# A change to a kernel

A Trainium2 kernel in raw Bass. Each change is traced through the code before it is run; then its result is given, and at the end why.

## The inputs

From the reference program:

~~~python
kernel_name = 'mk_seq_postln_d4_jaxref_r8_19e0b3'
~~~

The reference program's inputs, by name, type and shape:

~~~text
L0_attn_x: float32 [16, 256, 128]
L0_attn_Wq: float32 [6, 128, 128]
L0_attn_bq: float32 [6, 128]
L0_attn_Wk: float32 [6, 128, 128]
L0_attn_bk: float32 [6, 128]
L0_attn_Wv: float32 [6, 128, 128]
L0_attn_bv: float32 [6, 128]
L0_attn_Wo: float32 [6, 128, 128]
L0_attn_bo: float32 [6, 128]
L0_attn_W1: float32 [6, 128, 512]
L0_attn_b1: float32 [6, 512]
L0_attn_W2: float32 [6, 512, 128]
L0_attn_b2: float32 [6, 128]
L0_attn_ln1_g: float32 [6, 128]
L0_attn_ln1_b: float32 [6, 128]
L0_attn_ln2_g: float32 [6, 128]
L0_attn_ln2_b: float32 [6, 128]
L0_attn_lnf_g: float32 [128]
L0_attn_lnf_b: float32 [128]
L0_ffn_shared_w1: float32 [512, 128]
L0_ffn_shared_w2: float32 [128, 512]
L0_ffn_experts_w1: float32 [8, 512, 128]
L0_ffn_experts_w2: float32 [8, 128, 512]
L0_ffn_gate_w: float32 [8, 128]
L1_attn_p20_decay_log: float32 [64]
L1_attn_p20_theta: float32 [64]
L1_attn_ctrl_W: float32 [128, 544]
L1_attn_ctrl_b: float32 [544]
L1_attn_p20c_W: float32 [128, 384]
L1_attn_qconv_w: float32 [128, 4]
L1_attn_kconv_w: float32 [128, 4]
L1_attn_vconv_w: float32 [128, 4]
L1_attn_mnorm_scale: float32 [8]
L1_attn_vnorm_scale: float32 [128]
L1_attn_ramp_logit: float32 [128]
L1_attn_out_W: float32 [256, 128]
L1_attn_out_b: float32 [128]
L1_ffn_w_gate: float32 [352, 128]
L1_ffn_w_up: float32 [352, 128]
L1_ffn_w_down: float32 [128, 352]
L2_attn_Wq: float32 [128, 128]
L2_attn_bq: float32 [128]
L2_attn_Wk: float32 [128, 32]
L2_attn_bk: float32 [32]
L2_attn_Wv: float32 [128, 32]
L2_attn_bv: float32 [32]
L2_attn_Wc: float32 [32, 64]
L2_attn_We: float32 [64, 32]
L2_attn_Wo: float32 [128, 128]
L2_attn_bo: float32 [128]
L2_attn_gamma: float32 [128]
L2_attn_beta: float32 [128]
L2_ffn_w1_w: float32 [512, 128]
L2_ffn_w1_s: float32 [512]
L2_ffn_w2_w: float32 [512, 128]
L2_ffn_w2_s: float32 [512]
L2_ffn_h1_w: float32 [512, 512]
L2_ffn_h1_s: float32 [512]
L2_ffn_h2_w: float32 [512, 512]
L2_ffn_h2_s: float32 [512]
L2_ffn_w3_w: float32 [128, 512]
L2_ffn_w3_s: float32 [128]
L3_attn_Wq: float32 [128, 128]
L3_attn_Wk: float32 [128, 128]
L3_attn_Wv: float32 [128, 128]
L3_attn_Wo: float32 [128, 128]
L3_ffn_w_freq_real: float32 [128, 128]
L3_ffn_w_freq_imag: float32 [128, 128]
L3_ffn_bias: float32 [128]
~~~

## The kernel

This version passes the check below. Parts that the changes do not touch are left out, as marked.

~~~python
from contextlib import ExitStack
import numpy as np
import concourse.bass as bass
from concourse import mybir
ALU = mybir.AluOpType
ACT = mybir.ActivationFunctionType
AX_X = mybir.AxisListType.X
F32 = mybir.dt.float32
BF16 = mybir.dt.bfloat16
U32 = mybir.dt.uint32
P = 128
SEQS, S, D = 16, 256, 128
TOKENS = SEQS * S
GROUP = 512
GROUPS = TOKENS // GROUP
TILES = GROUP // P
# ... lines 17 to 26 left out
        last = nc_v(c).bn_stats(c.stats[:, t, :], rows[:, t, :])
# ... lines 28 to 31 left out
        last = nc_v(c).bn_aggr(c.meanvar[:, t, :], c.stats[:, t, :])
# ... lines 33 to 35 left out
def norm_apply(c, dve, nth, rows):
    dve.wait_ge(c.s_rstd, nth + 1)
    for t in range(TILES):
        last = nc_v(c).tensor_scalar(c.normed[:, t, :], rows[:, t, :], c.meanvar[:, t, 0:1], c.rstd[:, t:t + 1],
                                     ALU.subtract, ALU.mult)
    last.then_inc(c.s_normed, 1)
# ... lines 42 to 46 left out
def norm_tensor(c, pe, nth):
    pe.wait_ge(c.s_done, nth + 1)
    pe.wait_ge(c.s_normed, nth + 1)
    for t in range(TILES):
        last = c.nc.tensor.transpose(c.turned[:, t * P:(t + 1) * P], c.normed[:, t, :], c.ident[:])
    last.then_inc(c.s_turned, 1)
def norm_scalar(c, act, nth, at, gain=None, bias=None):
    act.wait_ge(c.s_turned, nth + 1)
    if gain is None:
        c.nc.scalar.activation(c.H[:, at], c.turned[:], ACT.Copy).then_inc(c.s_done, 1)
    else:
        c.nc.scalar.activation(c.H[:, at], c.turned[:], ACT.Identity, bias=bias, scale=gain).then_inc(c.s_done, 1)
def fetch_group(c, pool, nth, i):
    pool.wait_ge(c.s_done, nth + 1)
# ... lines 61 to 76 left out
        bank = c.bank
# ... lines 78 to 97 left out
            with pe.Fori(0, GROUPS) as i:
                pe.wait_ge(c.s_cur, i + (base + 1))
                for t in range(TILES):
                    nc.tensor.matmul(bank[4][:, t * P:(t + 1) * P], c.cur[:, t * P:(t + 1) * P], mix[:], start=True, stop=False)
                    last = nc.tensor.matmul(bank[4][:, t * P:(t + 1) * P], c.ones[0:1, 0:P], W["bias"][0:1], start=False, stop=True)
                last.then_inc(s_rows, 1)
                norm_tensor(c, pe, i + base)
        @block.vector
        def _(dve):
            dve.wait_ge(s_a, 1)
            nc.vector.tensor_copy(freq_t[:, 0, :], bank[1][:, 0:P])
            nc.vector.tensor_copy(freq_t[:, 1, :], bank[2][:, 0:P]).then_inc(s_at, 1)
            dve.wait_ge(s_m, 1)
            nc.vector.tensor_tensor(mix[:], bank[3][:, 0:P], c.ident[:], ALU.add).then_inc(s_mix, 1)
            rows = bank[4][:].rearrange("p (t d) -> p t d", t=TILES)
            with dve.Fori(0, GROUPS) as i:
                norm_vector(c, dve, i + base, rows, (s_rows, i + 1))
        @block.scalar
        def _(act):
            with act.Fori(0, GROUPS) as i:
                norm_scalar(c, act, i + base, ds(i * GROUP, GROUP))
    return base + GROUPS
HEADS, HD, HT = 16, 8, 4
VW = HD + 1
SEQ_G = GROUP // S
JT = S // P
LAYERS = 6
FAR = 2.0 ** 48
BITS = 8
PIECES = 9 * HD
KEYED = PIECES + BITS
SCORED = KEYED + 3
FILLS = 12
SLOTS = 4
def _bit_rows():
    bits = ((np.arange(S)[None, :] >> np.arange(BITS)[:, None]) & 1).astype(np.float32)
    q = np.tile(bits * -FAR, (1, HEADS))
    k = np.concatenate([np.tile(bits, (1, HEADS)), -np.ones((3, HEADS * S), np.float32)])
    short = lambda a: (np.ascontiguousarray(a, np.float32).view(np.uint32) >> 16).astype(np.uint16)
    return {"q_bits": short(q), "k_bits": short(k)}
class Chain:
    def __init__(self, c, sb, sem, tag, rows=None, normed=None):
        self.c = c
        self.rows = sb(tag + "rows", [P, TILES, D]) if rows is None else rows
        self.stats, self.meanvar = sb(tag + "stats", [P, TILES, 6]), sb(tag + "meanvar", [P, TILES, 2])
        self.vareps, self.rstd = sb(tag + "vareps", [P, TILES]), sb(tag + "rstd", [P, TILES])
        self.normed = sb(tag + "normed", [P, TILES, D]) if normed is None else normed
        self.s_rows, self.s_moved = sem(tag + "rows_ready"), sem(tag + "rows_moved")
        self.s_stats, self.s_meanvar, self.s_vareps = sem(tag + "stats_ready"), sem(tag + "meanvar_ready"), sem(tag + "vareps_ready")
        self.s_rstd, self.s_normed = sem(tag + "rstd_ready"), sem(tag + "normed_ready")
        self.s_turned, self.s_done = sem(tag + "turned_ready"), sem(tag + "group_done")
    def move(self, act, n, bank):
        act.wait_ge(self.s_rows, n + 1)
        self.c.nc.scalar.activation(self.rows[:].rearrange("p t d -> p (t d)"), bank, ACT.Copy).then_inc(self.s_moved, 1)
    def statistics(self, dve, n):
        V = self.c.nc.vector
        dve.wait_ge(self.s_moved, n + 1)
        for t in range(TILES):
            last = V.bn_stats(self.stats[:, t, :], self.rows[:, t, :])
        last.then_inc(self.s_stats, 1)
        dve.wait_ge(self.s_stats, n + 1)
        V.memset(self.c.scratch[:], 0.0)
        for t in range(TILES):
            last = V.bn_aggr(self.meanvar[:, t, :], self.stats[:, t, :])
        last.then_inc(self.s_meanvar, 1)
        dve.wait_ge(self.s_meanvar, n + 1)
        V.tensor_scalar(self.vareps[:], self.meanvar[:, :, 1], 1e-5, None, ALU.add).then_inc(self.s_vareps, 1)
# ... lines 165 to 176 stand in the diff
            last = self.c.nc.tensor.transpose(bank[:, t * P:(t + 1) * P], self.normed[:, t, :], self.c.ident)
        last.then_inc(self.s_turned, 1)
    def back(self, act, n, bank, at, gain, bias):
        act.wait_ge(self.s_turned, n + 1)
        self.c.nc.scalar.activation(self.c.H[:, at], bank, ACT.Identity, bias=bias, scale=gain).then_inc(self.s_done, 1)
def encoder(c, base):
    nc = c.nc
    with ExitStack() as ctx:
        own = []
        def sem(n):
            own.append(nc.alloc_semaphore(name="enc_" + n))
            return own[-1]
        def sb(n, shape, dt=F32): return ctx.enter_context(nc.sbuf_tensor("enc_" + n, shape, dt))
        W = load_stage(c, ctx, "s1")
        LQ, LR = load_stage(c, ctx, "layerq0"), load_stage(c, ctx, "layerr0")
        qs, ks = sb("qs", [P, SLOTS, HEADS, S], BF16), sb("ks", [P, SLOTS, HEADS, S], BF16)
        pieces = sb("pieces", [P, 2, 2, 3, GROUP], BF16)
        rest = sb("rest", [P, 2, GROUP])
        v = sb("v", [P, SLOTS, JT, HEADS, 32])
        mx = sb("mx", [P, 2, JT * HEADS])
        top, left = sb("top", [P, 2, JT * HEADS]), sb("left", [P, JT * HEADS])
        cut = sb("cut", [P, JT, P], BF16)
        turned_max = sb("turned_max", [3 * HEADS, S], BF16)
        fallen = sb("fallen", [P, 2, JT * HEADS])
        e = sb("e", [P, 2, HT * (S + P)])
        no = sb("no", [P, 1])
        o_t = sb("o_t", [P, HT, S])
        masked = sb("masked", [P, 2, JT * HEADS, VW])
        num, rec = sb("num", [P, 2, JT, HEADS // 2, VW]), sb("rec", [P, 2, JT, HEADS // 2])
        att, att_t = sb("att", [P, TILES, D]), sb("att_t", [P, GROUP])
        held = sb("held", [P, 2, 2, GROUP])
        hidden = sb("hidden", [P, 2, 4, GROUP])
        N1, N2 = Chain(c, sb, sem, "n1_"), Chain(c, sb, sem, "n2_")
        s_init, s_zero, s_rows_in = sem("init"), sem("zeroed"), sem("bit_rows_loaded")
        s_proj, s_high, s_rest, s_mid, s_low = sem("proj_ready"), sem("high_ready"), sem("rest_ready"), sem("mid_ready"), sem("low_ready")
        s_stored, s_loaded = [sem(f"pieces_stored{i}") for i in range(2)], [sem(f"pieces_loaded{i}") for i in range(SLOTS)]
        s_vp, s_v = sem("vproj_ready"), sem("v_moved")
        s_p1, s_mx = sem("scores_ready"), sem("max_taken")
        s_top, s_cut0, s_left0, s_cut1, s_cut2 = sem("floored"), sem("max_high"), sem("max_rest"), sem("max_mid"), sem("max_low")
        s_nm, s_nmm, s_nms, s_nml = sem("max_turned"), sem("max_moved"), sem("max_stored"), [sem(f"max_loaded{i}") for i in range(2)]
        s_fallen, s_u, s_masked = sem("fallen_ready"), sem("masked_sum_ready"), sem("masked_scaled")
        s_p2, s_e, s_pv = sem("scores_t_ready"), sem("exp_ready"), sem("pv_ready")
        s_ot, s_o, s_num, s_rec, s_att = sem("sums_moved"), sem("sums_turned"), sem("num_ready"), sem("rec_ready"), sem("att_ready")
        s_att_t, s_att_tm = sem("att_turned"), sem("att_t_moved")
        s_held = [sem("held1"), sem("held2")]
        s_h, s_g = sem("hidden_ready"), sem("gelu_ready")
        s_x0, s_inner, s_sum = sem("x0_loaded"), sem("inner_ready"), sem("sum_ready")
        bank = c.bank
        misc = bank[5]
        p1 = [bank[0], bank[1]]
        p2 = [c.psum[:, 1024:2048].rearrange("p (g q) -> p g q", g=4), bank[4].rearrange("p (g q) -> p g q", g=4)]
        o = [bank[6].rearrange("p (t q) -> p t q", t=2), bank[7].rearrange("p (t q) -> p t q", t=2)]
        up_bank, down_bank = [bank[2], bank[3], bank[4], bank[6]], bank[7]
        x0 = ks[:].rearrange("p a h q -> p (a h q)")[:, 0:2 * TOKENS].bitcast(F32)
        spare = lambda i: qs[:].rearrange("p a h q -> p (a h q)")[:, 2 * i * GROUP:2 * (i + 1) * GROUP].bitcast(F32)
        tiled = lambda a: a.rearrange("p (t d) -> p t d", t=TILES)
        N3 = Chain(c, sb, sem, "n3_", tiled(spare(0)), tiled(spare(1)))
        N4 = Chain(c, sb, sem, "n4_", tiled(spare(2)), tiled(spare(3)))
        inner, both = spare(4), spare(5)
        grp = lambda g: slice(g * GROUP, (g + 1) * GROUP)
        zero = W["zero"].rearrange("p (c q) -> p c q", c=JT)
        e_of = lambda T, ch: (e[:, T % 2, 0:HT * S].rearrange("p (g q) -> p g q", g=4), e[:, T % 2, HT * S:].rearrange("p (g q) -> p g q", g=4))[ch]
        def at(layer, per, k, nxt=0):
            return layer * per + (nxt * per + k)
        ctx.callback(nc.all_engine_barrier)
        ctx.callback(nc.clear_and_free_semaphores, own)
        def load(eng, layer, nxt, u):
            g, slot = u // SEQ_G, u % SLOTS
            eng.wait_ge(s_stored[g % 2], at(layer, 512, 128 * (g // 2 + 1), nxt))
            for b in range(3):
                rows = slice(3 * HD * b, 3 * HD * (b + 1))
                eng.dma_start(qs[rows, slot].rearrange("p h q -> p (h q)"),
                             c.params["q_pieces"][g, u % 2].rearrange("a (d h) c -> (a d) (h c)", h=HEADS)).then_inc(s_loaded[slot], 16)
                eng.dma_start(ks[rows, slot].rearrange("p h q -> p (h q)"),
                             c.params["k_pieces"][g, u % 2, b:b + 3].rearrange("a (d h) c -> (a d) (h c)", h=HEADS)).then_inc(s_loaded[slot], 16)
        block = ctx.enter_context(nc.Block())
        @block.sync
        def _(sp):
            W.start(sp)
            sp.dma_start(LQ.sb[:], c.params["layerq"][0]).then_inc(LQ.sem, 16)
            sp.dma_start(LR.sb[:], c.params["layerr"][0]).then_inc(LR.sem, 16)
# ... lines 258 to 277 left out
            def first(layer, nxt):
                store(layer, nxt, 0)
                load(sp, layer, nxt, 0)
                load(sp, layer, nxt, 1)
                store(layer, nxt, 1)
                load(sp, layer, nxt, 2)
                row_of_maxima(layer, nxt, 0)
            def attend(layer, last):
# ... lines 286 to 290 left out
                if not last:
                    sp.dma_start(LQ.sb[:], c.params["layerq"][1:][ds(layer, 1)].rearrange("l p w -> p (l w)")).then_inc(LQ.sem, 16)
                    first(layer, 1)
                    sp.wait_ge(N2.s_done, at(layer, GROUPS, 2 * GROUPS))
                    sp.dma_start(LR.sb[:], c.params["layerr"][1:][ds(layer, 1)].rearrange("l p w -> p (l w)")).then_inc(LR.sem, 16)
# ... lines 296 to 302 left out
        def _(pool):
# ... lines 304 to 327 left out
            def hold(layer, half, g):
                if half == 0:
                    pool.wait_ge(LR.sem, at(layer, 16, 16))
                    pool.wait_ge(N2.s_done, at(layer, GROUPS, g + 1))
                else:
                    pool.wait_ge(N1.s_done, at(layer, GROUPS, g + 1))
                if g >= 2:
                    pool.wait_ge((N1, N2)[half].s_rows, at(layer, GROUPS, g - 1))
                bias = (LR["bo"], LR["b2"])[half]
# ... lines 337 to 361 left out
            def attend(layer, last):
                for u in range(SEQS):
# ... lines 364 to 372 left out
                    elif m:
# ... lines 374 to 376 left out
                for g in range(GROUPS):
                    if g:
                        N2.root(pool, at(layer, GROUPS, g - 1))
# ... lines 380 to 389 left out
                N2.root(pool, at(layer, GROUPS, GROUPS - 1))
# ... lines 391 to 397 left out
        def _(pe):
            T_ = nc.tensor
            def project(layer, nxt, g, w, b):
                pe.wait_ge(LQ.sem, at(layer, 16, 16, nxt))
                pe.wait_ge(N2.s_done, at(layer, GROUPS, g + 1, nxt))
# ... lines 403 to 408 left out
            def fill(layer, nxt, u, f):
# ... lines 410 to 414 left out
                elif f == 0:
# ... lines 416 to 463 left out
                        last = T_.transpose(bank[6 + half][:, a:a + P], o_t[:, 2 * half + tt, j * P:(j + 1) * P], c.ident)
                last.then_inc(s_o, 1)
            def turn_att(layer, g, b):
                pe.wait_ge(s_att, at(layer, 32, 4 * (g + 1)))
                for t in range(TILES):
                    last = T_.transpose(b[:, t * P:(t + 1) * P], att[:, t, :], c.ident)
                last.then_inc(s_att_t, 1)
            def att_rows(layer, g, b):
                pe.wait_ge(s_att_tm, at(layer, GROUPS, g + 1))
                pe.wait_ge(s_held[0], at(layer, GROUPS, g + 1))
                for t in range(TILES):
                    sl = slice(t * P, (t + 1) * P)
                    T_.matmul(b[:, sl], att_t[:, sl], LR["wo"], start=True, stop=False)
                    last = T_.matmul(b[:, sl], held[:, 0, g % 2, sl], c.ident, start=False, stop=True)
                last.then_inc(N1.s_rows, 1)
            def up(layer, g):
                pe.wait_ge(N1.s_done, at(layer, GROUPS, g + 1))
                for f in range(4):
                    if g:
                        pe.wait_ge(s_g, at(layer, 4 * GROUPS, 4 * (g - 1) + f + 1))
                    elif f < 3:
                        pe.wait_ge(s_e, at(layer, 128, 127 + f // 2))
                    else:
                        pe.wait_ge(s_num, at(layer, 32, 31))
                    T_.matmul(up_bank[f], LR["w1"][:, f * P:(f + 1) * P], c.H[:, grp(g)], start=True, stop=True).then_inc(s_h, 1)
            def down(layer, g):
                pe.wait_ge(s_held[1], at(layer, GROUPS, g + 1))
                if g:
                    pe.wait_ge(N2.s_moved, at(layer, GROUPS, g))
                else:
                    pe.wait_ge(s_num, at(layer, 32, 32))
                for t in range(TILES):
                    sl = slice(t * P, (t + 1) * P)
                    T_.matmul(down_bank[:, sl], held[:, 1, g % 2, sl], c.ident, start=True, stop=False)
                    for f in range(4):
                        if t == 0:
                            pe.wait_ge(s_g, at(layer, 4 * GROUPS, 4 * g + f + 1))
                        last = T_.matmul(down_bank[:, sl], hidden[:, g % 2, f, sl], LR["w2"][:, f * P:(f + 1) * P], start=False, stop=(f == 3))
                last.then_inc(N2.s_rows, 1)
            def rows_of(chain, src, b):
                for t in range(TILES):
                    last = T_.transpose(b[:, t * P:(t + 1) * P], src[:, t * P:(t + 1) * P], c.ident)
                last.then_inc(chain.s_rows, 1)
            def close(k):
                if 0 <= k - 2 < GROUPS:
                    g = k - 2
                    pe.wait_ge(N2.s_done, GROUPS * LAYERS + g + 1)
                    if g == 0:
                        pe.wait_ge(N1.s_done, GROUPS * LAYERS)
                    if g >= 3:
                        pe.wait_ge(N4.s_moved, g - 2)
                    rows_of(N3, c.H[:, grp(g)], bank[0])
                if 0 <= k - 3 < GROUPS:
                    g = k - 3
                    if g >= 3:
                        pe.wait_ge(N4.s_done, g - 2)
                    N3.turn(pe, g, bank[1])
                if 0 <= k - 4 < GROUPS:
                    g = k - 4
                    pe.wait_ge(s_sum, g + 1)
                    pe.wait_ge(N3.s_moved, min(g + 3, GROUPS))
                    if g + 2 >= GROUPS:
                        pe.wait_ge(N4.s_moved, g)
                    rows_of(N4, both, bank[0])
                if 0 <= k - 5 < GROUPS:
                    g = k - 5
                    pe.wait_ge(s_inner, min(g + 3, GROUPS))
                    if g + 2 >= GROUPS:
# ... lines 532 to 538 stand in the diff
                        fills = (lambda k: fill(layer, 0, u + 2, 3 * T + k)) if u + 2 < SEQS else (lambda k: None)
                        scores_t(layer, u, T, 0)
                        fills(0)
                        scores_t(layer, u, T, 1)
                        fills(1)
# ... lines 544 to 551 stand in the diff
                            project(layer, 0, m + 2, 1, misc)
                        if T == 1 and odd:
                            if m + 1 < GROUPS:
                                pe.wait_ge(s_v, at(layer, GROUPS, m + 2))
                            else:
                                pe.wait_ge(N1.s_moved, at(layer, GROUPS, m))
                            masked_sum(layer, u)
                        if T == 2 and u + 1 < SEQS:
                            if not odd and m + 2 < GROUPS:
                                pe.wait_ge(s_rest, at(layer, 2 * GROUPS, 2 * (m + 2) + 2))
                            else:
                                pe.wait_ge(s_masked, at(layer, SEQS, u + 1))
                            turn_max(layer, 0, u + 1)
                        if T == 3 and not odd and m:
                            pe.wait_ge(s_nmm, at(layer, SEQS, u + 2))
                            turn_att(layer, m - 1, misc)
                        if T:
                            values(layer, u, T - 1)
                        elif u:
                            values(layer, u - 1, 3)
                        fills(2)
                        if T == 0 and not odd:
                            if m + 2 < GROUPS:
                                pe.wait_ge(s_rest, at(layer, 2 * GROUPS, 2 * (m + 2) + 1))
                            else:
                                pe.wait_ge(N1.s_done, at(layer, GROUPS, m - 1))
                            masked_sum(layer, u)
                        if T == 0 and odd and m + 1 < GROUPS:
                            if m:
                                pe.wait_ge(N1.s_moved, at(layer, GROUPS, m))
                            else:
                                pe.wait_ge(s_nmm, at(layer, SEQS, u + 1))
                            project_v(layer, 0, m + 1, misc)
                        if T == 1 and u:
                            turn_sums(layer, u - 1, 1)
                        if T == 3:
                            turn_sums(layer, u, 0)
                            if odd and m:
                                if u + 1 < SEQS:
                                    pe.wait_ge(s_nmm, at(layer, SEQS, u + 2))
                                else:
                                    pe.wait_ge(s_masked, at(layer, SEQS, u + 1))
                                N1.turn(pe, at(layer, GROUPS, m - 1), misc)
                values(layer, SEQS - 1, 3)
                up(layer, 0)
                turn_sums(layer, SEQS - 1, 1)
                for g in range(GROUPS):
                    if g + 1 < GROUPS:
                        up(layer, g + 1)
                    if g == 0:
                        turn_att(layer, GROUPS - 1, bank[0])
                    if g == 1:
                        att_rows(layer, GROUPS - 1, bank[1])
                    if g == 3 and not last_layer:
                        pe.wait_ge(N1.s_done, at(layer, GROUPS, GROUPS))
                        for w in range(2):
                            project(layer, 1, 0, w, bank[w])
                    if g == 4 and not last_layer:
                        pe.wait_ge(s_rest, at(layer, 2 * GROUPS, 3, 1))
                        project_v(layer, 1, 0, bank[0])
                    if g == 5 and not last_layer:
                        for f in range(3, 6):
                            fill(layer, 1, 0, f)
                    if g == 6 and not last_layer:
                        for f in range(9, 12):
                            fill(layer, 1, 0, f)
                    if g == 7 and not last_layer:
                        for f in range(3, 6):
                            fill(layer, 1, 1, f)
                        pe.wait_ge(N2.s_done, at(layer, GROUPS, GROUPS + 6))
                        turn_max(layer, 1, 0)
                    down(layer, g)
                    if g:
                        if g == 1:
                            pe.wait_ge(N1.s_done, at(layer, GROUPS, GROUPS - 1))
                        elif g == 7 and not last_layer:
                            pe.wait_ge(s_nmm, at(layer, SEQS, 1, 1))
                        else:
                            pe.wait_ge(N2.s_done, at(layer, GROUPS, GROUPS + g - 1))
                        N2.turn(pe, at(layer, GROUPS, g - 1), misc)
# ... lines 632 to 647 left out
                pe.wait_ge(N2.s_done, at(layer, GROUPS, 2 * GROUPS - 1))
                N2.turn(pe, at(layer, GROUPS, GROUPS - 1), misc)
# ... lines 650 to 666 left out
            for layer in range(LAYERS - 1):
                attend(layer, False)
            attend(LAYERS - 1, True)
        @block.vector
        def _(dve):
            V = nc.vector
            def rest_of(layer, nxt, g, w, b):
                n = at(layer, 2 * GROUPS, 2 * g + w, nxt)
                dve.wait_ge(s_high, n + 1)
                if g:
                    dve.wait_ge(s_low, at(layer, 2 * GROUPS, 2 * g + w - 1, nxt))
                V.scalar_tensor_tensor(out=rest[:, w], in0=b, scalar=LQ[("bq", "bk")[w]], in1=pieces[:, g % 2, w, 0],
                                       op0=ALU.add, op1=ALU.subtract).then_inc(s_rest, 1)
            def move_v(layer, nxt, g, b):
                dve.wait_ge(s_vp, at(layer, GROUPS, g + 1, nxt))
                s = SEQ_G * g % SLOTS
                for i in range(SEQ_G):
                    bias = LQ["bv"].rearrange("p (h d) -> p h d", d=HD).unsqueeze(1).broadcast_to([P, JT, HEADS, HD])
                    last = V.tensor_tensor(v[:, s + i, :, :, 1:VW], b[:, i * S:(i + 1) * S].rearrange("p (c h d) -> p c h d", c=JT, d=HD), bias, ALU.add)
                last.then_inc(s_v, 1)
            def reduce(layer, nxt, u, f):
                dve.wait_ge(s_p1, at(layer, SEQS * FILLS, FILLS * u + f + 1, nxt))
                j = f // 8
                h0 = (2 * f, 4 * (f - 8))[j]
                n = 2 + 2 * j
                V.tensor_reduce(mx[:, u % 2, j * HEADS + h0:j * HEADS + h0 + n], p1[f % 2].rearrange("p (h k) -> p h k", h=n), AX_X, ALU.max)\
                    .then_inc(s_mx, 1)
                if f == FILLS - 1:
                    dve.wait_ge(s_mx, at(layer, SEQS * FILLS, FILLS * (u + 1), nxt))
                    V.tensor_tensor(top[:, u % 2], mx[:, u % 2], W["floor"], ALU.max).then_inc(s_top, 1)
            def scale_masked(layer, u):
                dve.wait_ge(s_u, at(layer, SEQS, u + 1))
                dve.wait_ge(s_fallen, at(layer, SEQS, u + 1))
                f = fallen[:, u % 2].unsqueeze(2).broadcast_to([P, JT * HEADS, VW])
                V.tensor_tensor(masked[:, u % 2], misc[:, 0:JT * HEADS * VW].rearrange("p (h v) -> p h v", v=VW), f, ALU.mult).then_inc(s_masked, 1)
            def normalise(layer, u, half):
                n = at(layer, 32, 2 * u + half)
                hh = HEADS // 2
                dve.wait_ge(s_o, n + 1)
                dve.wait_ge(s_masked, at(layer, SEQS, u + 1))
                sums = bank[6 + half].rearrange("p (j h v) -> p j h v", j=JT, v=32)[:, :, :, 0:VW]
                mine = masked[:, u % 2].rearrange("p (j h) v -> p j h v", j=JT)[:, :, hh * half:hh * half + hh]
                V.tensor_tensor(num[:, half], sums, mine, ALU.add).then_inc(s_num, 1)
                dve.wait_ge(s_num, n + 1)
                V.reciprocal(rec[:, half].unsqueeze(3), num[:, half, :, :, 0:1]).then_inc(s_rec, 1)
                dve.wait_ge(s_rec, n + 1)
                if u % 2 == 0 and u and half == 0:
                    dve.wait_ge(s_att_t, at(layer, GROUPS, u // 2))
                t0 = JT * (u % 2)
                out = att[:, t0:t0 + JT, half * (D // 2):(half + 1) * (D // 2)].rearrange("p j (h d) -> p j h d", d=HD)
                V.tensor_tensor(out, num[:, half, :, :, 1:VW], rec[:, half].unsqueeze(3).broadcast_to([P, JT, hh, HD]), ALU.mult).then_inc(s_att, 1)
            def close(k):
                if 0 <= k - 2 < GROUPS:
                    N3.statistics(dve, k - 2)
                if 0 <= k - 4 < GROUPS:
                    N4.statistics(dve, k - 4)
                if 0 <= k - 2 < GROUPS:
                    if k - 2:
                        dve.wait_ge(N3.s_turned, k - 2)
                    N3.apply(dve, k - 2)
                if 0 <= k - 4 < GROUPS:
                    if k - 4:
                        dve.wait_ge(N4.s_turned, k - 4)
                    N4.apply(dve, k - 4)
            def attend(layer, last):
                for u in range(SEQS):
                    m, odd = u // 2, u % 2
# ... lines 734 to 740 stand in the diff
                            scale_masked(layer, u)
                        red(2)
                        if T == 0 and not odd:
                            scale_masked(layer, u)
                        if T == 0 and odd and m + 1 < GROUPS:
                            move_v(layer, 0, m + 1, misc)
                        if T == 1 and odd and m:
# ... lines 748 to 755 stand in the diff
                for g in range(1, GROUPS + 1):
                    n = at(layer, GROUPS, g - 1)
                    go_on = not last
                    if g > 1:
                        dve.wait_ge(N2.s_turned, n)
                    N2.statistics(dve, n)
                    if g == 1:
                        N1.statistics(dve, at(layer, GROUPS, GROUPS - 1))
                    if g == 3 and go_on:
                        for w in range(2):
                            rest_of(layer, 1, 0, w, bank[w])
                    if g == 4 and go_on:
                        move_v(layer, 1, 0, bank[0])
                    if 5 <= g and go_on:
                        u, f0 = ((0, 3), (0, 9), (1, 3), (1, 9))[g - 5]
                        for f in range(f0, f0 + 3):
                            reduce(layer, 1, u, f)
                    N2.apply(dve, n)
                    if g == 1:
                        N1.apply(dve, at(layer, GROUPS, GROUPS - 1))
                    if g == 3 and go_on:
                        for w in range(2):
                            rest_of(layer, 1, 1, w, bank[w])
                    if 4 <= g < GROUPS and go_on:
                        u, f0 = ((0, 0), (0, 6), (1, 0), (1, 6))[g - 4]
                        for f in range(f0, f0 + 3):
                            reduce(layer, 1, u, f)
                    if last:
                        close(g)
                if last:
                    for k in range(GROUPS + 1, GROUPS + 4):
                        close(k)
            W.wait(dve)
            h = c.H[:].rearrange("p (g s) -> p g s", s=S)
            V.tensor_tensor(h, h, W["pos"].unsqueeze(1).broadcast_to([P, SEQS, S]), ALU.add).then_inc(N2.s_done, GROUPS)
            dve.wait_ge(s_init, 1)
            for g in range(2):
                for w in range(2):
                    rest_of(0, 0, g, w, bank[w])
            move_v(0, 0, 0, bank[0])
            for u in range(2):
                for f in range(FILLS):
                    reduce(0, 0, u, f)
            for layer in range(LAYERS - 1):
                attend(layer, False)
            attend(LAYERS - 1, True)
        @block.scalar
        def _(act):
            A = nc.scalar
            def high(layer, nxt, g, w, b):
                act.wait_ge(s_proj, at(layer, 2 * GROUPS, 2 * g + w + 1, nxt))
                if g >= 2:
                    act.wait_ge(s_stored[g % 2], at(layer, 512, 128 * (g // 2), nxt))
                A.activation(pieces[:, g % 2, w, 0], b, ACT.Identity, bias=LQ[("bq", "bk")[w]]).then_inc(s_high, 1)
            def move_max(layer, nxt, u):
                act.wait_ge(s_nm, at(layer, SEQS, u + 1, nxt))
                A.activation(turned_max[:], misc[0:3 * HEADS, 0:S], ACT.Copy).then_inc(s_nmm, 1)
            def fall(layer, nxt, u):
                act.wait_ge(s_top, at(layer, SEQS, u + 1, nxt))
                A.activation(fallen[:, u % 2], top[:, u % 2], ACT.Exp, scale=-HD ** -0.5).then_inc(s_fallen, 1)
            def expo(layer, u, T):
                if 4 * u + T >= 2:
                    act.wait_ge(s_pv, at(layer, SEQS * HT, 4 * u + T - 1))
                for ch in range(JT):
                    act.wait_ge(s_p2, at(layer, 128, 8 * u + 2 * T + ch + 1))
                    A.activation(e_of(T, ch), p2[ch], ACT.Exp, scale=HD ** -0.5).then_inc(s_e, 1)
            def move_sums(layer, u, half):
                act.wait_ge(s_pv, at(layer, SEQS * HT, 4 * u + 2 * half + 2))
                A.activation(o_t[:, 2 * half:2 * half + 2].rearrange("p t q -> p (t q)"), bank[6 + half], ACT.Copy).then_inc(s_ot, 1)
            def move_att(layer, g, b):
                act.wait_ge(s_att_t, at(layer, GROUPS, g + 1))
                A.activation(att_t[:], b, ACT.Copy).then_inc(s_att_tm, 1)
            def gelu(layer, g):
                if g >= 2:
                    act.wait_ge(N2.s_rows, at(layer, GROUPS, g - 1))
                for f in range(4):
                    act.wait_ge(s_h, at(layer, 4 * GROUPS, 4 * g + f + 1))
                    A.activation(hidden[:, g % 2, f], up_bank[f], ACT.Gelu, bias=LR["b1"][:, f:f + 1]).then_inc(s_g, 1)
            def back1(layer, g, b):
                N1.back(act, at(layer, GROUPS, g), b, grp(g), LR["g1"], LR["be1"])
            def back2(layer, g):
                N2.back(act, at(layer, GROUPS, g), misc, grp(g), LR["g2"], LR["be2"])
            def close(k):
                if 0 <= k - 2 < GROUPS:
                    if k - 2:
                        act.wait_ge(N3.s_normed, k - 2)
                    N3.move(act, k - 2, bank[0])
                if 0 <= k - 3 < GROUPS:
                    g = k - 3
                    act.wait_ge(N3.s_turned, g + 1)
                    if g:
                        act.wait_ge(s_sum, g)
                    A.activation(inner, bank[1], ACT.Identity, bias=W["bf"], scale=W["gf"]).then_inc(s_inner, 1)
                if 0 <= k - 4 < GROUPS:
                    if k - 4:
                        act.wait_ge(N4.s_normed, k - 4)
                    N4.move(act, k - 4, bank[0])
                if 0 <= k - 5 < GROUPS:
                    g = k - 5
# ... lines 855 to 873 stand in the diff
                            if u + 1 < SEQS:
                                move_max(layer, 0, u + 1)
                            move_sums(layer, u, 0)
                        if T == 3 and m:
                            if not odd:
                                move_att(layer, m - 1, misc)
                            else:
                                back1(layer, m - 1, misc)
                gelu(layer, 0)
                move_sums(layer, SEQS - 1, 1)
                for g in range(GROUPS):
                    if g + 1 < GROUPS:
                        gelu(layer, g + 1)
                    if g == 0:
                        move_att(layer, GROUPS - 1, bank[0])
                    if g == 1:
                        N1.move(act, at(layer, GROUPS, GROUPS - 1), bank[1])
                    if g == 3 and not last:
                        for w in range(2):
                            high(layer, 1, 0, w, bank[w])
                    if g == 7 and not last:
                        fall(layer, 1, 0)
                        move_max(layer, 1, 0)
                    if g:
                        act.wait_ge(N2.s_normed, at(layer, GROUPS, g))
                    N2.move(act, at(layer, GROUPS, g), down_bank)
                    if g:
                        back2(layer, g - 1)
                    if g == 2:
                        back1(layer, GROUPS - 1, bank[0])
                    if g == 3 and not last:
                        for w in range(2):
                            high(layer, 1, 1, w, bank[w])
                    if last:
                        close(g)
                back2(layer, GROUPS - 1)
                if last:
                    for k in range(GROUPS, GROUPS + 5):
                        close(k)
            W.wait(act)
            act.wait_ge(LQ.sem, 16)
            for g in range(2):
                for w in range(2):
                    high(0, 0, g, w, bank[w])
            fall(0, 0, 0)
            move_max(0, 0, 0)
            for layer in range(LAYERS - 1):
                attend(layer, False)
            attend(LAYERS - 1, True)
    return base
def rope_attention(c, base):
    nc = c.nc
    with ExitStack() as ctx:
        own = []
        def sem(n):
            own.append(nc.alloc_semaphore(name="rope_" + n))
            return own[-1]
        def sb(n, shape, dt=F32): return ctx.enter_context(nc.sbuf_tensor("rope_" + n, shape, dt))
        W = load_stage(c, ctx, "s7")
        scored = PIECES + 3
        qs, ks = sb("qs", [P, SLOTS, HEADS, S], BF16), sb("ks", [P, SLOTS, HEADS, S], BF16)
        pieces = sb("pieces", [P, 2, 2, 3, GROUP], BF16)
        part, full, rest = sb("part", [P, 2, 2, GROUP]), sb("full", [P, 2, GROUP]), sb("rest", [P, 2, GROUP])
        v = sb("v", [P, SLOTS, JT, HEADS, 32])
        mx, left = sb("mx", [P, 2, JT * HEADS]), sb("left", [P, JT * HEADS])
        cut = sb("cut", [P, JT, P], BF16)
        turned_max = sb("turned_max", [3 * HEADS, S], BF16)
# ... lines 941 to 946 left out
        N1 = Chain(c, sb, sem, "n_")
# ... lines 948 to 958 left out
        bank = c.bank
# ... lines 960 to 967 left out
        def load(eng, u):
            g, slot = u // SEQ_G, u % SLOTS
            eng.wait_ge(s_stored[g % 2], 128 * (g // 2 + 1))
            for b in range(3):
                rows = slice(3 * HD * b, 3 * HD * (b + 1))
                eng.dma_start(qs[rows, slot].rearrange("p h q -> p (h q)"),
                              c.params["q_pieces"][g, u % 2].rearrange("a (d h) c -> (a d) (h c)", h=HEADS)).then_inc(s_loaded[slot], 16)
                eng.dma_start(ks[rows, slot].rearrange("p h q -> p (h q)"),
                              c.params["k_pieces"][g, u % 2, b:b + 3].rearrange("a (d h) c -> (a d) (h c)", h=HEADS)).then_inc(s_loaded[slot], 16)
# ... lines 977 to 980 left out
        def _(sp):
# ... lines 982 to 997 left out
            for g in range(AHEAD):
                for w in range(2):
                    store(g, w)
                if g < 2:
                    load(sp, 2 * g)
                if g == 0:
                    load(sp, 1)
# ... lines 1005 to 1014 left out
        def _(pool):
# ... lines 1016 to 1056 left out
            for u in range(SEQS):
# ... lines 1058 to 1068 left out
                elif m and m + 2 < GROUPS:
# ... lines 1070 to 1072 left out
        def _(pe):
# ... lines 1074 to 1161 left out
            for u in range(SEQS):
                m, odd = u // 2, u % 2
                ahead = odd and m + AHEAD < GROUPS
                for T in range(HT):
# ... lines 1166 to 1175 left out
                    if T == 1 and not odd and m + 1 < GROUPS:
                        if m >= 2:
                            pe.wait_ge(N1.s_done, m - 1)
                        elif m:
# ... lines 1180 to 1183 left out
                    if T == 2 and u + 1 < SEQS:
                        if not odd:
                            if m + 1 < GROUPS:
                                pe.wait_ge(s_v, m + 2)
                            else:
                                pe.wait_ge(N1.s_done, m - 1)
                        elif ahead:
# ... lines 1191 to 1199 left out
                    elif u:
# ... lines 1201 to 1216 left out
                    if T == 3:
                        turn_sums(u, 0)
                        if odd and m:
                            if ahead:
                                pe.wait_ge(s_part, 4 * (m + AHEAD) + 4)
                            elif u + 1 < SEQS:
# ... lines 1223 to 1232 left out
        def _(dve):
# ... lines 1234 to 1269 left out
            for u in range(SEQS):
                m, odd = u // 2, u % 2
                ahead = odd and m + AHEAD < GROUPS
                for T in range(HT):
# ... lines 1274 to 1289 left out
                    if T == 2 and odd and m:
                        N1.apply(dve, m - 1)
# ... lines 1292 to 1297 left out
            N1.apply(dve, GROUPS - 1)
        @block.scalar
        def _(act):
# ... lines 1301 to 1321 left out
            def back(g, b):
                act.wait_ge(N1.s_turned, g + 1)
                A.activation(c.H[:, grp(g)], b, ACT.Copy).then_inc(N1.s_done, 1)
# ... lines 1325 to 1328 left out
            for u in range(SEQS):
                m, odd = u // 2, u % 2
                for T in range(HT):
                    expo(u, T)
                    if T == 0:
                        if u + 3 < SEQS:
                            load(act, u + 3)
# ... lines 1336 to 1491 left out
        self.sem = c.sem(tag + "step")
# ... lines 1493 to 1536 left out
        bank = c.bank
# ... lines 1538 to 1625 left out
def linear_attention(c, base):
    nc = c.nc
    with ExitStack() as ctx:
# ... lines 1629 to 1647 left out
        inner, both = sb("inner", [P, GROUP]), sb("both", [P, GROUP])
        N1, N2 = Chain(c, sb, sem, "n1_"), Chain(c, sb, sem, "n2_")
# ... lines 1650 to 1656 left out
        bank = c.bank
# ... lines 1658 to 1670 left out
        def _(pool):
# ... lines 1672 to 1674 left out
            for k in SLOTS_K:
# ... lines 1676 to 1684 left out
                if 0 <= k - 2 < GROUPS:
                    N2.root(pool, k - 2)
# ... lines 1687 to 1698 left out
                if 0 <= k - 1 < GROUPS:
# ... lines 1700 to 1702 left out
                    if g:
                        pool.wait_ge(N2.s_rows, g)
                    G.tensor_tensor(both[:], inner[:], c.H[:, grp(g)], ALU.add).then_inc(s_sum, 1)
        @block.tensor
        def _(pe):
# ... lines 1708 to 1719 left out
            def sums(g, t):
# ... lines 1721 to 1723 left out
                elif g:
# ... lines 1725 to 1742 left out
            for k in SLOTS_K:
                if 0 <= k - 1 < GROUPS:
                    g = k - 1
                    pe.wait_ge(s_att, g + 1)
                    if g:
                        pe.wait_ge(N2.s_moved, g)
# ... lines 1749 to 1769 left out
                if 0 <= k - 2 < GROUPS:
# ... lines 1771 to 1773 left out
                    N2.turn(pe, k - 2, bank[7])
# ... lines 1775 to 1777 left out
                if 0 <= k - 1 < GROUPS:
                    g = k - 1
                    if g:
                        pe.wait_ge(N2.s_done, g)
# ... lines 1782 to 1786 left out
                    last.then_inc(N2.s_rows, 1)
        @block.vector
        def _(dve):
# ... lines 1790 to 1853 left out
            for k in SLOTS_K:
# ... lines 1855 to 1858 left out
                if 0 <= k - 2 < GROUPS:
                    N2.statistics(dve, k - 2)
# ... lines 1861 to 1867 left out
                if 0 <= k - 2 < GROUPS:
                    if k - 2:
                        dve.wait_ge(N2.s_turned, k - 2)
                    N2.apply(dve, k - 2)
# ... lines 1872 to 1874 left out
                if 0 <= k - 1 < GROUPS:
                    if k - 1:
                        dve.wait_ge(N1.s_turned, k - 1)
                    N1.apply(dve, k - 1)
# ... lines 1879 to 1882 left out
        def _(act):
# ... lines 1884 to 1886 left out
            for k in SLOTS_K:
# ... lines 1888 to 1892 left out
                if 0 <= k - 2 < GROUPS:
                    if k - 2:
                        act.wait_ge(N2.s_normed, k - 2)
                    N2.move(act, k - 2, bank[6])
# ... lines 1897 to 1918 left out
                if 0 <= k - 1 < GROUPS:
                    if k - 1:
                        act.wait_ge(N1.s_normed, k - 1)
                    N1.move(act, k - 1, bank[6])
                if 0 <= k - 2 < GROUPS:
                    act.wait_ge(N2.s_turned, k - 1)
                    A.activation(c.H[:, grp(k - 2)], bank[7], ACT.Copy).then_inc(N2.s_done, 1)
# ... lines 1926 to 1942 left out
        bank = c.bank
# ... lines 1944 to 2020 left out
        bank = c.bank
# ... lines 2022 to 2026 left out
def delta_inputs(c, base, W, q_all, k_all, ka_all, dec_all, bv_all, pn_all):
    nc = c.nc
    with ExitStack() as ctx:
# ... lines 2030 to 2049 left out
        bank = c.bank
# ... lines 2051 to 2053 left out
        both = lambda a: a[:].unsqueeze(1).broadcast_to([P, SEQ_G, S])
# ... lines 2055 to 2058 left out
        def _(pool):
            nc.gpsimd.memset(padded[:], 0.0)
            nc.gpsimd.memset(bv_all[:], 0.0).then_inc(s_fill, 1)
            pool.wait_ge(c.s_done, base + 1)
# ... lines 2063 to 2218 left out
def delta_scan(c, W, q_all, k_all, ka_all, dec_all, bv_all):
    nc = c.nc
    with ExitStack() as ctx:
# ... lines 2222 to 2242 left out
        bank = c.bank
# ... lines 2244 to 2302 left out
        def _(dve):
# ... lines 2304 to 2325 left out
            def ask(i):
# ... lines 2327 to 2331 left out
                elif i < PAIRS:
# ... lines 2333 to 2391 left out
        bank = c.bank
# ... lines 2393 to 2449 left out
        self.sem = c.sem(f"par_{name}_loaded")
# ... lines 2451 to 2458 left out
def build(nc, x_t, params, layouts, consts_layout, out):
    c = Ctx()
    c.nc, c.params, c.layouts, c.x_t = nc, params, layouts, x_t
    with ExitStack() as ctx:
        def sb(n, shape, dt=F32): return ctx.enter_context(nc.sbuf_tensor(n, shape, dt))
        def sem(n): return ctx.enter_context(nc.semaphore(n))
        c.sem = sem
# ... lines 2466 to 2476 left out
        c.psum = ctx.enter_context(nc.psum_tensor("psum", [P, 8 * 512], F32))
        c.bank = [c.psum[:, b * 512:(b + 1) * 512] for b in range(8)]
        c.turned = c.bank[0]
        c.s_cur, c.s_stats, c.s_meanvar, c.s_vareps = sem("group_ready"), sem("stats_ready"), sem("meanvar_ready"), sem("vareps_ready")
        c.s_rstd, c.s_normed, c.s_turned, c.s_done = sem("rstd_ready"), sem("normed_ready"), sem("turned_ready"), sem("group_done")
# ... lines 2482 to 2486 left out
        with nc.Block() as block:
# ... lines 2488 to 2494 left out
            def _(dve):
# ... lines 2496 to 2498 left out
                nc.vector.memset(c.minus_half[:], -0.5).then_inc(c.s_done, 1)
# ... lines 2500 to 2504 left out
        with nc.Block() as block:
            @block.sync
            def _(sp):
                sp.wait_ge(c.s_done, base + 1)
# ... lines 2509 to 2511 left out
    layout, at = {}, 0
# ... lines 2513 to 2641 left out
~~~

## The check

Each version is built for the chip and then run in the instruction-level simulator with its race detector on. The run must end, and the outputs must be finite and agree with the reference within bounds. A version can fail by a data race, a semaphore race, a deadlock, NaN or inf, wrong values, a read of memory that it has not written, or a refusal by the build. The simulator fills memory that was never written with NaN and refuses most reads of bytes that still belong to an earlier tile.

## Change 1, to the kernel above

~~~diff
--- before.py
+++ after.py
@@ -165,12 +165,13 @@
     def root(self, pool, n):
         pool.wait_ge(self.s_vareps, n + 1)
         self.c.nc.gpsimd.tensor_tensor(self.rstd[:], self.vareps[:], self.c.minus_half[:], ALU.pow).then_inc(self.s_rstd, 1)
-    def apply(self, dve, n):
+    def apply(self, dve, n, tiles=range(TILES)):
         dve.wait_ge(self.s_rstd, n + 1)
-        for t in range(TILES):
+        for t in tiles:
             last = self.c.nc.vector.tensor_scalar(self.normed[:, t, :], self.rows[:, t, :], self.meanvar[:, t, 0:1],
                                                   self.rstd[:, t:t + 1], ALU.subtract, ALU.mult)
-        last.then_inc(self.s_normed, 1)
+        if t == TILES - 1:
+            last.then_inc(self.s_normed, 1)
     def turn(self, pe, n, bank):
         pe.wait_ge(self.s_normed, n + 1)
         for t in range(TILES):
@@ -532,7 +533,6 @@
                         pe.wait_ge(N4.s_done, g)
                     N4.turn(pe, g, bank[1])
             def attend(layer, last_layer):
-                pe.wait_ge(LR.sem, at(layer, 16, 16))
                 for u in range(SEQS):
                     m, odd = u // 2, u % 2
                     for T in range(HT):
@@ -544,8 +544,12 @@
                         if T == 0 and not odd and m + 2 < GROUPS:
                             if m >= 2:
                                 pe.wait_ge(N1.s_done, at(layer, GROUPS, m - 1))
+                            elif m == 0:
+                                pe.wait_ge(N2.s_done, at(layer, GROUPS, GROUPS))
                             project(layer, 0, m + 2, 0, misc)
                         if T == 0 and odd and m:
+                            if m == 1:
+                                pe.wait_ge(LR.sem, at(layer, 16, 16))
                             att_rows(layer, m - 1, misc)
                         if T == 1 and not odd and m + 2 < GROUPS:
                             pe.wait_ge(s_masked, at(layer, SEQS, u + 1))
@@ -734,7 +738,11 @@
                     for T in range(HT):
                         red = (lambda k: reduce(layer, 0, u + 2, 3 * T + k)) if u + 2 < SEQS else (lambda k: None)
                         red(0)
+                        if T == 2 and odd and m:
+                            N1.apply(dve, at(layer, GROUPS, m - 1), (0, 1))
                         red(1)
+                        if T == 2 and odd and m:
+                            N1.apply(dve, at(layer, GROUPS, m - 1), (2, 3))
                         if T < 2 and not odd and m + 2 < GROUPS:
                             rest_of(layer, 0, m + 2, T, misc)
                         if T == 1 and odd:
@@ -748,8 +756,6 @@
                             N1.statistics(dve, at(layer, GROUPS, m - 1))
                         if T == 1 and u:
                             normalise(layer, u - 1, 1)
-                        if T == 2 and odd and m:
-                            N1.apply(dve, at(layer, GROUPS, m - 1))
                         if T == 3:
                             normalise(layer, u, 0)
                 normalise(layer, SEQS - 1, 1)
@@ -855,19 +861,20 @@
                     act.wait_ge(N4.s_turned, g + 1)
                     A.activation(c.H[:, grp(g)], bank[1], ACT.Copy).then_inc(N4.s_done, 1)
             def attend(layer, last):
-                act.wait_ge(LR.sem, at(layer, 16, 16))
                 for u in range(SEQS):
                     m, odd = u // 2, u % 2
                     for T in range(HT):
                         expo(layer, u, T)
-                        if T == 0 and u + 3 < SEQS:
-                            load(act, layer, 0, u + 3)
                         if T < 2 and not odd and m + 2 < GROUPS:
                             high(layer, 0, m + 2, T, misc)
                         if T == 0 and odd and m:
+                            if m == 1:
+                                act.wait_ge(LR.sem, at(layer, 16, 16))
                             N1.move(act, at(layer, GROUPS, m - 1), misc)
                         if T == 0 and u:
                             move_sums(layer, u - 1, 1)
+                        if T == 0 and u + 3 < SEQS:
+                            load(act, layer, 0, u + 3)
                         if T == 1 and u + 1 < SEQS:
                             fall(layer, 0, u + 1)
                         if T == 2:
~~~

### Trace

1. The hunks in order.
 - `Chain.apply` gains `tiles=range(TILES)` and increments `s_normed` only when its last `t` is 3.
 - PE `attend` loses the opening `pe.wait_ge(LR.sem, at(layer, 16, 16))`.
 - PE at T 0, m 0, even u gains a wait for `N2.s_done` at 8·layer+8 before `project` into `misc` (bank 5). At u 3 it gains the `LR.sem` wait before `att_rows`.
 - DVE at T 2, odd u, m>0 calls `N1.apply` in two halves, around `red(1)`. The whole call after `red(2)` goes.
 - ACT `attend` loses its opening `LR.sem` wait and gets it at u 3 before `N1.move`. `load(act, ..., u + 3)` moves behind `high`, `N1.move` and `move_sums`.

2. Does `s_normed` still rise once per group? In `apply(n, (0, 1))` the loop ends with t=1, so there is no increment. In `(2, 3)` it ends with t=3, one increment on the t=3 instruction. Default callers (N1 at g == 1, N2, N3, N4, other stages) end with t=3 as before. The Trainium skill says the VectorE queue is strict FIFO and a next op waits for the pipe to drain, so tiles 0, 1 and the reduce precede tile 3's completion. `N1.turn` waits for n+1, so it cannot start after the first half. Count holds.

3. Does the earlier `apply` overwrite `N1.normed` under a transpose? At u=5 (m=2) it writes group 1; the previous reader is `N1.turn` of group 0 at u=3, T 3. `N1.statistics` of group 1 at u=5, T 1 waits `s_moved`, which ACT raises after `s_rows` from `att_rows(layer, 1)` on PE at u=5, T 0. That follows the turn of group 0 in PE's order, and matmuls complete in program order. At u=15 `red` does nothing, yet this chain does not use `red`. At u=3 of a later layer the reader is group 7's turn in the old layer, whose `back1` ACT has run before this layer's `N1.move`. Closed.

4. Can the earlier `s_rstd` wait lock? At T 2 the only DVE work it overtakes is `red(1)` and `red(2)`, that is f=7 and f=8 of u+2. `s_top` needs f=11, so neither of these raises it for pool's cut. `root` needs `s_vareps`, issued by DVE in T 1. The pool lines around the N1 root are left out; from the printed inputs nothing it requires comes from f=7 or f=8. PE may stop in a fill that needs those reduces, but `N1.statistics` is already supplied by then. No cycle appears.

5. Which LR readers precede the moved waits? On PE, `LR["wo"]` appears in `att_rows`, first called at u=3 with m=1, directly behind the new wait; `w1` and `w2` come after all u. On ACT, `LR["g1"]` is first used by `back1` at u=3, T 3, behind the wait at u=3, T 0; `b1` comes in `gelu` later. `project` and `high` use LQ. Pool's `hold` keeps its own `LR.sem` wait. Values: layer 0 needs 16, layer 1 needs 32, layer 5 needs 96; each DMA adds 16 and only one is open. The next LR DMA waits for `N2.s_done` at 8·layer+16, which lies behind this layer's LR waits and reads. Neither a stale read nor two competing increments.

6. The removed PE wait also meant that the old layer's last `back2` had finished, because SP loads LR after `N2.s_done` reaches that count. Who still reads PSUM when PE enters layer 1? The old end is `N2.turn(..., 7, misc)`, then ACT `back2(layer, 7)` reads bank 5. In u=0, T 0 PE issues scores into banks 2, 3 and 4, fills into banks 0 and 1, then `project(layer, 0, 2, 0, misc)`. `project`'s printed wait is only `g + 1`=3, or 8·layer+3, which does not cover group 7. The new wait is 8·layer+8: layer 1 asks 16, and DVE's initial 8 plus eight `back2` increments give exactly 16. Layer 0 asks 8, given by DVE's initial increment. It covers bank 5.

7. Banks 2, 3, 4, 6: old readers are the last `gelu` activations. `down(layer, 7)` waits for `s_g` at 4·7+f+1 up to 32, so PE has seen them all. Bank 7: read by `N2.move` of group 7. Before the last `N2.turn` PE waits `s_normed`, which follows `statistics`, which waits `s_moved`. So bank 7 is free too. Banks 0 and 1: the last old reduces, (1, 9) to (1, 11), are issued by DVE at g=8 before `N2.apply`, whose `s_normed` PE awaited. All free without the LR wait.

8. Is the m==1 `project` without a wait damaged now? At u=2, bank 5 was last written by `turn_max(..., 2)` at u=1, T 2, and read by `move_max` in ACT's T 2, before `expo(1, 3)`. That concerns u=1 and u=2 only, after the u=0 wait; the removed wait at layer start never ordered it. The body of `scores_t` is left out, and the change does not alter this relation.

9. ACT starting early: `expo(layer, 0, 0)` writes `e`; the old readers finished before `move_sums(layer, 15, 1)`, which waited `s_pv` at 64·layer+64. `high` for group 2 waits `s_proj`, then `s_stored[0]` for group 0. `move_sums(layer, 0, 0)` writes `o_t`, whose old transposes PE ran before the last norm. `fallen` and `turned_max` are written in ACT's order with unchanged waits. Fine.

10. The delayed load: at u=1 it fills slot 0 with u=4. PE's readers of slot 0 are scores of u=0; ACT has passed `s_p2` of u=1, so they are over. Later issue only strengthens this. In layer 1, u=0, slot 3 was last read by the old u=15 scores, again earlier in PE order than the scores behind `s_p2`. The count on `s_stored`: u=0 asks `s_stored[1]` for group 1, and group 3 cannot be stored until `high` at u=2. Each `s_loaded` slot keeps its sequence.

11. Does delaying the load lock PE? At u=2, ACT waits for `s_proj` of group 3, while PE must pass scores of u=2 and fills of u=4; u=4 was loaded at u=1. At u=3 ACT waits for `N1.s_rows` and for `s_pv` of u=2, T 3; PE needs fills of u=5, loaded at u=2. The load made at u=3 is u=6, first filled at u=4. At u=12 the last load is u=15, first filled at u=13. No circular need.

12. Does the new PE `N2.s_done` wait or the u=3 LR wait lock? `back2` of group 7 stands in ACT's stream before the new `expo`; DVE's `N2.apply` and pool's last `root` likewise stand in their old layer. SP issues LR after that count without needing new-layer work. ACT at u=3 waits for the same DMA. Both are satisfiable.

13. Weighing: the riskiest new access is `project(layer, 0, 2, 0, misc)` writing bank 5 near the old layer's `back2`, and `pe.wait_ge(N2.s_done, at(layer, GROUPS, GROUPS))` closes it with the exact count. Remaining doubt lies in the left-out bodies of `scores_t`, `fill` and pool's `attend`. The forecast is that the version passes.

Verdict before the run: it passes the check (chance of passing: 88 in 100).

### Result

The version passed the check. It also gave the right result on a Trainium2 chip.

## Why change 1 passed

A near version failed with a data race:

~~~text
PsumBankConflict: PSUM bank conflict (core 0): Activation READ(psum) and the earlier PE WRITE(psum) both use PSUM bank 5, partitions 0-31, and nothing orders them: the earlier instruction is PE instruction #2247 and engine Activation is only synchronized with PE instructions through #2234.
Prior Instruction I-5947 :  PE Matmult wait:S[enc_n2_group_done]>=11 out=[dt.float32@psum_set+2560:[[4096, 128], [1, 512]]] in=[dt.float32@H_set+1024:[[4096, 128], [1, 512]], dt.float32@par_layerq0_set:[[514, 128], [1, 128]]] start_tensor_calc=True stop_tensor_calc=True tile_size=(128, 128) tile_position=(0, 0)  update:S[enc_proj_ready]++1
[cut]
~~~

From that version to this one:

~~~diff
--- before.py
+++ after.py
@@ -545,4 +545,6 @@
                             if m >= 2:
                                 pe.wait_ge(N1.s_done, at(layer, GROUPS, m - 1))
+                            elif m == 0:
+                                pe.wait_ge(N2.s_done, at(layer, GROUPS, GROUPS))
                             project(layer, 0, m + 2, 0, misc)
                         if T == 0 and odd and m:
~~~

The easiest break was bank 5 (`misc`) at a layer boundary. The old layer ends with `back2(layer, GROUPS - 1)`, an ACT read of `misc`; the next layer's PE stream soon issues `project(layer, 0, m + 2, 0, misc)`.

The removed `pe.wait_ge(LR.sem, at(layer, 16, 16))` ordered these indirectly: SP starts the LR load only after `sp.wait_ge(N2.s_done, at(layer, GROUPS, 2 * GROUPS))`. The new `pe.wait_ge(N2.s_done, at(layer, GROUPS, GROUPS))` restores that order. In layer 1 it asks 16: DVE's initial 8 plus eight `back2` increments.

The near version lacks only that line. Its message names a PE write to bank 5 with `enc_n2_group_done>=11` and `H_set+1024`. That is `project` for group 2 of layer 1, since 8 + 3 = 11. That threshold covers only the `back2` calls of groups 0 to 2. PE's earlier `pe.wait_ge(N2.s_done, at(layer, GROUPS, 2 * GROUPS - 1))`, which asks 15 in layer 0, covers those of groups 3 to 6, so `back2(0, 7)` is the `back2` call left uncovered. The message does not say which ACT read met it; likely the last one, `back2(0, 7)`.

The conflict itself comes from the message. The PSUM page of the Trainium skill agrees: two engines must not use one bank and quadrant at once, and guarding belongs to software. For the reads of LR, moving the LR waits to u = 3 is safe because `LR["wo"]` and `LR["g1"]` are first used there in the attention part.

The trace in hindsight. Step 6 decided it: it found the order that the removed wait had carried, counted 3 against 8 (11 against 16 in layer 1), and named `back2(layer, 7)` on bank 5. The near version's message shows exactly that threshold of 11. 

Steps 4 and 8 lean partly on left-out lines (pool's N1 `root`, the body of `scores_t`). The pass settles, for the simulator, the doubts about a lock from the earlier `apply` and about the `m == 1` use of bank 5. The separate chip run gave the right result.

To carry over. When a wait for a weight load is moved later in a kernel that reuses PSUM banks across layers, follow what the load itself waited for, and check that each early bank write still has a wait whose count covers the previous layer's last reader.
